# A change to a kernel

A Trainium2 kernel in Tile for eight cores. Each change is traced through the code before it is run; then its result is given, and at the end why.

## The inputs

From the reference program:

~~~python
kernel_name = 'mk_flamingo_gated_d1_seqx_r2_091c78'
~~~

The reference program's inputs, by name, type and shape, before any split over the cores:

~~~text
x: bfloat16 [16, 256, 512]
ctx_1024: bfloat16 [16, 256, 512]
g_xattn: bfloat16 [1]
g_ffn: bfloat16 [1]
L0_xattn_Wq: bfloat16 [512, 512]
L0_xattn_Wk: bfloat16 [512, 512]
L0_xattn_Wv: bfloat16 [512, 512]
L0_xattn_Wo: bfloat16 [512, 512]
L0_xattn_bo: bfloat16 [512]
L0_ffn_router_w: bfloat16 [512, 8]
L0_ffn_w_gate: bfloat16 [8, 512, 256]
L0_ffn_w_up: bfloat16 [8, 512, 256]
L0_ffn_w_down: bfloat16 [8, 256, 512]
L0_ffn_ws_gate: bfloat16 [512, 512]
L0_ffn_ws_up: bfloat16 [512, 512]
L0_ffn_ws_down: bfloat16 [512, 512]
~~~

## The kernel

This version passes the check below.

~~~python
from concourse import mybir, bass
from concourse.libnrt import PhysicalAddress, get_dma_mask_from_physical, logical_to_physical_core_id
from concourse.masks import make_identity
BF = mybir.dt.bfloat16
F32 = mybir.dt.float32
AF = mybir.ActivationFunctionType
ALU = mybir.AluOpType
AX = mybir.AxisListType
SCALE = float(1.0 / (32.0 ** 0.5))
NEG = -1.0e30
def input_shard_spec():
    cores = ("core_a", "core_b", "hbm")
    return {"x": (cores, None, None), "ctx_1024": (cores, None, None)}
def kernel(tc, ins, outs):
    nc = tc.nc
    x, ctx, out = ins["x"], ins["ctx_1024"], outs[0]
    from contextlib import ExitStack
    with ExitStack() as st:
        sb = st.enter_context(tc.sbuf_pool(name="sb", bufs=1))
        wk = st.enter_context(tc.sbuf_pool(name="wk", bufs=2))
        ps = st.enter_context(tc.psum_pool(name="ps", bufs=1))
        def bank(dtype=F32, shape=None, tag="m", bufs=2, name="m"):
            return ps.tile(shape or [128, 512], dtype, tag=tag, bufs=bufs, name=name)
        every = []
        PE = mybir.EngineType.PE
        warm = sb.tile([128, 512], BF, name="warm")
        nc.vector.memset(warm[:], 0.0)
        half = sb.tile([128, 4], F32, name="half")
        nc.vector.memset(half[:], -0.5)
        tdum = sb.tile([128, 1], F32, name="tdum")
        nc.scalar.activation(out=tdum[:], in_=half[:, 0:1], func=AF.Exp)
        ident = sb.tile([128, 128], BF, name="ident")
        make_identity(nc, ident[:])
        maskU = sb.tile([128, 2, 128], BF, name="maskU")
        nc.gpsimd.memset(maskU[:], 0.0)
        nc.gpsimd.affine_select(
            out=maskU[:], in_=maskU[:], pattern=[[0, 2], [-1, 128]], compare_op=ALU.is_ge,
            fill=NEG, base=0, channel_multiplier=1,
        )
        xs = sb.tile([128, 4, 512], BF, name="xs")
        cT = [sb.tile([128, 4, 256], BF, name=f"cT{b}") for b in range(2)]
        xv = x.rearrange("b (t p) d -> p (b t) d", p=128)
        wkq = sb.tile([128, 8, 512], BF, name="wkq", tag="big0")
        wvo = sb.tile([128, 8, 512], BF, name="wvo", tag="big1")
        wT = {"k": wkq[:, 0:4, :], "q": wkq[:, 4:8, :], "v": wvo[:, 0:4, :], "o": wvo[:, 4:8, :]}
        wraw = {"q": sb.tile([128, 4, 512], BF, name="wraw", tag="cw0")[:]}
        gx = sb.tile([128, 2], BF, name="gx")
        bo = sb.tile([128, 512], BF, name="bo")
        rw = sb.tile([128, 4, 8], BF, name="rw")
        wsg = sb.tile([128, 4, 512], BF, name="wsg")
        wsu = sb.tile([128, 4, 512], BF, name="wsu")
        wsd = sb.tile([128, 4, 512], BF, name="wsd")
        cflat = ctx.rearrange("b t d -> (b t) d")
        qv = ins["L0_xattn_Wq"].rearrange("(a p) d -> p a d", p=128)
        nc.sync.dma_start(out=xs[:, 0, :], in_=xv[:, 0, :])
        nc.scalar.dma_start(out=xs[:, 1, :], in_=xv[:, 1, :])
        nc.sync.dma_start_transpose(out=wT["k"][:, :, 0:256], in_=ins["L0_xattn_Wk"][0:256, :])
        nc.sync.dma_start_transpose(out=cT[0][:], in_=cflat[0:256, :])
        nc.scalar.dma_start(out=wraw["q"][:, 0:2, :], in_=qv[:, 0:2, :])
        nc.sync.dma_start_transpose(out=wT["k"][:, :, 256:512], in_=ins["L0_xattn_Wk"][256:512, :])
        nc.scalar.dma_start(out=wraw["q"][:, 2:4, :], in_=qv[:, 2:4, :])
        nc.sync.dma_start_transpose(out=wT["v"], in_=ins["L0_xattn_Wv"][:, :])
        nc.scalar.dma_start(out=xs[:, 2:4, :], in_=xv[:, 2:4, :])
        nc.sync.dma_start_transpose(out=cT[1][:], in_=cflat[256:512, :])
        nc.sync.dma_start_transpose(out=wT["o"], in_=ins["L0_xattn_Wo"][:, :])
        nc.gpsimd.dma_start(out=gx[:, 0:1], in_=ins["g_xattn"].rearrange("(a o) -> a o", a=1).broadcast_to([128, 1]))
        nc.gpsimd.dma_start(out=gx[:, 1:2], in_=ins["g_ffn"].rearrange("(a o) -> a o", a=1).broadcast_to([128, 1]))
        nc.gpsimd.dma_start(out=rw[:], in_=ins["L0_ffn_router_w"].rearrange("(a p) e -> p a e", p=128))
        nc.gpsimd.dma_start(out=bo[:], in_=ins["L0_xattn_bo"].rearrange("(a o) -> a o", a=1).broadcast_to([128, 512]))
        nc.sync.dma_start(out=wsg[:], in_=ins["L0_ffn_ws_gate"].rearrange("(a p) f -> p a f", p=128))
        nc.sync.dma_start(out=wsu[:], in_=ins["L0_ffn_ws_up"].rearrange("(a p) f -> p a f", p=128))
        wg, wu, wd = [], [], []
        for e in range(8):
            g = sb.tile([128, 4, 256], BF, name=f"wg{e}")
            u = sb.tile([128, 4, 256], BF, name=f"wu{e}")
            wg.append(g)
            wu.append(u)
        def load_gu():
            for e in range(8):
                nc.sync.dma_start(out=wg[e][:], in_=ins["L0_ffn_w_gate"][e].rearrange("(a p) f -> p a f", p=128))
                yield 1
                nc.sync.dma_start(out=wu[e][:], in_=ins["L0_ffn_w_up"][e].rearrange("(a p) f -> p a f", p=128))
                yield 1
        gu_loads = load_gu()
        for _ in range(4):
            next(gu_loads)
        for e in range(0, 8, 2):
            wd.append(sb.tile([128, 2, 2, 512], BF, name=f"wd{e}"))
        def load_down():
            nc.gpsimd.dma_start(out=wsd[:], in_=ins["L0_ffn_ws_down"].rearrange("(a p) f -> p a f", p=128))
            for e2 in range(4):
                nc.gpsimd.dma_start(
                    out=wd[e2][:], in_=ins["L0_ffn_w_down"][2 * e2 : 2 * e2 + 2].rearrange("e (a p) d -> p e a d", p=128)
                )
        def evac(out_ap, in_ap, eng):
            if eng == "a":
                nc.scalar.copy(out=out_ap, in_=in_ap)
            else:
                nc.vector.tensor_copy(out=out_ap, in_=in_ap)
        def ln_stats(src, nt, name):
            mv = sb.tile([128, nt, 2], F32, name=f"mv{name}")
            for t in range(nt):
                bs = wk.tile([128, 6], F32, name="bs")
                nc.vector.bn_stats(out=bs[:], in_=src[:, t, :])
                nc.vector.bn_aggr(out=mv[:, t, :], in_=bs[:])
            rs = sb.tile([128, nt], F32, name=f"rs{name}")
            nc.vector.tensor_scalar(out=rs[:], in0=mv[:, :, 1], scalar1=1e-5, scalar2=None, op0=ALU.add)
            nc.gpsimd.tensor_tensor(out=rs[:], in0=rs[:], in1=half[:, 0:nt], op=ALU.pow)
            return mv, rs
        def ln_norm(src, nt, st_, dst):
            mv, rs = st_
            for t in range(nt):
                nc.vector.tensor_scalar(
                    out=dst[:, t, :], in0=src[:, t, :], scalar1=mv[:, t, 0:1], scalar2=rs[:, t : t + 1],
                    op0=ALU.subtract, op1=ALU.mult,
                )
        def transpose_tok(src, dst, eng, tag="m"):
            pt = bank(BF, [128, 4, 256], tag=tag)
            for kd in range(4):
                for t in range(2):
                    nc.tensor.transpose(pt[:, kd, t * 128 : (t + 1) * 128], src[:, t, kd * 128 : (kd + 1) * 128], ident[:])
            for q in range(2):
                evac(dst[q] if isinstance(dst[q], bass.AP) else dst[q][:], pt[:, 2 * q : 2 * q + 2, :], eng[q])
        def transpose_w(n, half_, tag, eng):
            pt = bank(BF, [128, 4, 256], tag=tag)
            for kd in range(4):
                for o in range(2):
                    nc.tensor.transpose(
                        pt[:, kd, o * 128 : (o + 1) * 128], wraw[n][:, 2 * half_ + o, kd * 128 : (kd + 1) * 128], ident[:]
                    )
            dst = wT[n][:, :, half_ * 256 : (half_ + 1) * 256]
            if eng == "b":
                evac(dst[:, 0:2, :], pt[:, 0:2, :], "v")
                evac(dst[:, 2:4, :], pt[:, 2:4, :], "a")
            else:
                evac(dst, pt[:], eng)
            yield 530
        xT = [[sb.tile([128, 2, 256], BF, name=f"xT{b}_{q}") for q in range(2)] for b in range(2)]
        heads = {}
        vA = [sb.tile([128, 2, 16, 33], BF, name=f"vA{b}") for b in range(2)]
        xn = sb.tile([128, 4, 512], BF, name="xn", tag="cw1")
        for b in range(2):
            nc.gpsimd.memset(vA[b][:, :, :, 32:33], 1.0)
        def proj_T(n, b, hp, eng, tag="m", split=False):
            n_og = 1 if split else 2
            for g0 in range(2 * hp, 2 * hp + 2, n_og):
                p = bank(F32, [128, n_og, 256], tag=tag)
                dst = sb.tile([128, n_og, 256], BF, name=f"{n}T{b}_{g0}")
                for o2 in range(n_og):
                    og = g0 + o2
                    for kd in range(4):
                        nc.tensor.matmul(
                            p[:, o2, :], lhsT=wT[n][:, kd, og * 128 : (og + 1) * 128],
                            rhs=cT[b][:, kd, :] if n == "k" else xT[b][kd // 2][:, kd % 2, :],
                            start=(kd == 0), stop=(kd == 3),
                        )
                    heads[n, b, og] = dst[:, o2, :]
                    if o2 < n_og - 1:
                        yield 525
                if n == "k":
                    evac(dst[:], p[:], eng)
                elif eng == "a":
                    nc.scalar.mul(out=dst[:], in_=p[:], mul=SCALE)
                else:
                    nc.vector.tensor_scalar(out=dst[:], in0=p[:], scalar1=SCALE, scalar2=None, op0=ALU.mult)
                yield 525
        def proj_v(b, t, eng, tag="m", h0=0, nh=16):
            p = bank(F32, [128, nh * 32], tag=tag)
            for kd in range(4):
                nc.tensor.matmul(
                    p[:], lhsT=cT[b][:, kd, t * 128 : (t + 1) * 128], rhs=wT["v"][:, kd, h0 * 32 : (h0 + nh) * 32],
                    start=(kd == 0), stop=(kd == 3),
                )
                if kd == 1:
                    yield 33 * nh
            evac(vA[b][:, t, h0 : h0 + nh, 0:32], p[:].rearrange("p (h d) -> p h d", h=nh), eng)
            yield 33 * nh
        def run(g):
            for _ in g:
                pass
        ysb = [sb.tile([128, 2, 512], BF, name=f"ysb{b}") for b in range(2)]
        def att_S(u):
            b, og, hf = u["id"]
            rs = (2 * hf, 2 * hf + 1)
            S = ps.tile([128, 2, 512], F32, tag="s", bufs=2, name="s")
            for i, r in enumerate(rs):
                nc.tensor.matmul(
                    S[:, i, :].rearrange("p (a k) -> p a k", a=4)[:, 0:3:2, :], lhsT=ident[:], rhs=maskU[:],
                    start=True, stop=False, skip_group_check=True,
                )
            for i, r in enumerate(rs):
                sl = slice(32 * r, 32 * r + 32)
                nc.tensor.matmul(
                    S[:, i, 0:128], lhsT=heads["q", b, og][sl, 0:128], rhs=heads["k", b, og][sl, 0:128],
                    start=False, stop=True, tile_position=(32 * r, 0), skip_group_check=True,
                )
            for i, r in enumerate(rs):
                sl = slice(32 * r, 32 * r + 32)
                nc.tensor.matmul(
                    S[:, i, 128:384], lhsT=heads["q", b, og][sl, 128:256], rhs=heads["k", b, og][sl, 0:256],
                    start=False, stop=True, tile_position=(32 * r, 0), skip_group_check=True,
                )
            m0 = wk.tile([128, 2], F32, name="m0", bufs=3)
            m1 = wk.tile([128, 2], F32, name="m1", bufs=3)
            nc.vector.tensor_reduce(out=m0[:], in_=S[:, :, 0:128], axis=AX.X, op=ALU.max, negate=True)
            nc.vector.tensor_reduce(out=m1[:], in_=S[:, :, 128:384], axis=AX.X, op=ALU.max, negate=True)
            E_ = wk.tile([128, 2, 384], BF, name="E_", bufs=4)
            for i in range(2):
                nc.scalar.activation(out=E_[:, i, 0:128], in_=S[:, i, 0:128], func=AF.Exp, bias=m0[:, i : i + 1])
            for i in range(2):
                nc.scalar.activation(out=E_[:, i, 128:384], in_=S[:, i, 128:384], func=AF.Exp, bias=m1[:, i : i + 1])
            u["E"] = E_
        def att_T(u, eng):
            u["P"] = wk.tile([128, 2, 384], BF, name="P", bufs=4)
            if eng == "dma":
                nc.sync.dma_start_transpose(
                    out=u["P"][:].rearrange("p h (c q) -> p (h c) q", c=3), in_=u["E"][:].rearrange("p h k -> p (h k)")
                )
                return
            pp = bank(BF, [128, 2, 384], tag="a")
            for i in range(2):
                for k3 in range(3):
                    nc.tensor.transpose(pp[:, i, k3 * 128 : (k3 + 1) * 128], u["E"][:, i, k3 * 128 : (k3 + 1) * 128], ident[:])
            evac(u["P"][:], pp[:], eng)
        def att_V(u):
            b, og, hf = u["id"]
            P = u["P"]
            Y = bank(F32, [128, 2, 2, 33], tag="a")
            for i in range(2):
                h = og * 4 + 2 * hf + i
                nc.tensor.matmul(Y[:, 0, i, :], lhsT=P[:, i, 0:128], rhs=vA[b][:, 0, h, :], start=True, stop=True)
                nc.tensor.matmul(Y[:, 1, i, :], lhsT=P[:, i, 128:256], rhs=vA[b][:, 0, h, :], start=True, stop=False)
                nc.tensor.matmul(Y[:, 1, i, :], lhsT=P[:, i, 256:384], rhs=vA[b][:, 1, h, :], start=False, stop=True)
            rc = wk.tile([128, 2, 2, 1], F32, name="rc", bufs=3)
            nc.vector.reciprocal(out=rc[:], in_=Y[:, :, :, 32:33])
            nc.vector.tensor_tensor(
                out=ysb[b][:, :, (og * 4 + 2 * hf) * 32 : (og * 4 + 2 * hf + 2) * 32].rearrange("p a (h d) -> p a h d", h=2),
                in0=Y[:, :, :, 0:32], in1=rc[:].broadcast_to([128, 2, 2, 32]), op=ALU.mult,
            )
        tg = sb.tile([128, 2], F32, name="tg")
        xb = sb.tile([128, 4, 512], F32, name="xb", tag="big2")
        tgbo = sb.tile([128, 512], F32, name="tgbo")
        yT = [sb.tile([128, 4, 256], BF, name=f"yT{b}") for b in range(2)]
        x2 = [sb.tile([128, 2, 512], F32, name=f"x2_{b}") for b in range(2)]
        x2n = [sb.tile([128, 2, 512], BF, name=f"x2n{b}") for b in range(2)]
        x2T = [sb.tile([128, 4, 256], BF, name=f"x2T{b}") for b in range(2)]
        wbc = [None, None]
        def post_steps(b):
            keep = {}
            def flip(src, dst):
                if b == 0:
                    transpose_tok(src, [dst[:, 0:2, :], dst[:, 2:4, :]], "aa" if dst is yT[b] else "vv", tag="m")
                else:
                    for t in range(2):
                        nc.sync.dma_start_transpose(out=dst[:, :, t * 128 : (t + 1) * 128], in_=src[:, t, :])
            def s0():
                flip(ysb[b], yT[b])
            def s1(t):
                p = bank(tag="ma"[b])
                for kd in range(4):
                    nc.tensor.matmul(
                        p[:], lhsT=yT[b][:, kd, t * 128 : (t + 1) * 128], rhs=wT["o"][:, kd, :],
                        start=(kd == 0), stop=(kd == 3),
                    )
                nc.vector.scalar_tensor_tensor(
                    out=x2[b][:, t, :], in0=p[:], scalar=tg[:, 0:1], in1=xb[:, 2 * b + t, :], op0=ALU.mult, op1=ALU.add
                )
                if t == 1:
                    keep["ln"] = ln_stats(x2[b], 2, f"f{b}")
            def s1b():
                ln_norm(x2[b], 2, keep["ln"], x2n[b])
            def s2():
                flip(x2n[b], x2T[b])
            wts = sb.tile([128, 2, 8], BF, name=f"wts{b}")
            def s3():
                lp = bank(F32, [128, 2, 8], tag="a")
                for t in range(2):
                    for kd in range(4):
                        nc.tensor.matmul(
                            lp[:, t, :], lhsT=x2T[b][:, kd, t * 128 : (t + 1) * 128], rhs=rw[:, kd, :],
                            start=(kd == 0), stop=(kd == 3),
                        )
                lg = sb.tile([128, 2, 8], F32, name=f"lg{b}")
                nc.vector.tensor_copy(out=lg[:], in_=lp[:])
                srt = sb.tile([128, 2, 8], F32, name=f"srt{b}")
                ew = sb.tile([128, 2, 8], F32, name=f"ew{b}")
                sm = sb.tile([128, 2], F32, name=f"sm{b}")
                for t in range(2):
                    nc.vector.max(out=srt[:, t, :], in_=lg[:, t, :])
                nm = sb.tile([128, 2], F32, name=f"nm{b}")
                nc.vector.tensor_scalar(out=nm[:], in0=srt[:, :, 0], scalar1=-1.0, scalar2=None, op0=ALU.mult)
                for t in range(2):
                    nc.scalar.activation(
                        out=ew[:, t, :], in_=lg[:, t, :], func=AF.Exp, bias=nm[:, t : t + 1], accum_out=sm[:, t : t + 1]
                    )
                keep.update(lg=lg, srt=srt, ew=ew, sm=sm)
            def s3b():
                lg, srt, ew, sm = keep["lg"], keep["srt"], keep["ew"], keep["sm"]
                rsm = sb.tile([128, 2], F32, name=f"rsm{b}")
                nc.vector.reciprocal(out=rsm[:], in_=sm[:])
                for t in range(2):
                    nc.vector.scalar_tensor_tensor(
                        out=ew[:, t, :], in0=lg[:, t, :], scalar=srt[:, t, 5:6], in1=ew[:, t, :], op0=ALU.is_ge, op1=ALU.mult
                    )
                    nc.vector.tensor_scalar(
                        out=wts[:, t, :], in0=ew[:, t, :], scalar1=rsm[:, t : t + 1], scalar2=None, op0=ALU.mult
                    )
                wbc[b] = sb.tile([128, 8, 256], BF, name=f"wbc{b}", tag=f"cw{b}")
            def s4(ep):
                p = bank(F32, [128, 2, 256], tag="a")
                for e2 in range(2):
                    for t in range(2):
                        nc.tensor.matmul(
                            p[:, e2, t * 128 : (t + 1) * 128],
                            lhsT=wts[:, t, ep * 2 + e2 : ep * 2 + e2 + 1].broadcast_to([128, 128]), rhs=ident[:],
                            start=True, stop=True,
                        )
                evac(wbc[b][:, ep * 2 : ep * 2 + 2, :], p[:], "va"[ep % 2])
            return s0, s1, s1b, s2, s3, s3b, s4
        hs = [sb.tile([128, 20, 256], BF, name=f"hs{b}", tag=f"big{3 + b}") for b in range(2)]
        def glu(b, k, tanh, own, pool_scale):
            wg_, wu_, f0, dst, e = (wsg, wsu, 256 * k, 2 * k, None) if k < 2 else (wg[k - 2], wu[k - 2], 0, 2 * k, k - 2)
            if own:
                g = bank(F32, [128, 2, 256])[:]
                u = bank(F32, [128, 2, 256])[:]
            else:
                gu = ps.tile([128, 2, 2, 256], F32, tag="s", bufs=2, name="s")
                g, u = gu[:, 0], gu[:, 1]
            def mm(w_, o, ft):
                fs = slice(f0 + ft * 128, f0 + (ft + 1) * 128)
                for kd in range(4):
                    nc.tensor.matmul(o[:, ft, :], lhsT=w_[:, kd, fs], rhs=x2T[b][:, kd, :], start=(kd == 0), stop=(kd == 3))
            s = wk.tile([128, 2, 256], BF, name="s_act", bufs=3)
            def act():
                if tanh:
                    th = wk.tile([128, 2, 256], F32, name="th", bufs=2)
                    nc.scalar.activation(out=th[:], in_=g, func=AF.Tanh, scale=0.5)
                    return th
                nc.scalar.activation(out=s[:], in_=g, func=AF.Silu)
            mm(wg_, g, 0)
            yield 525
            mm(wg_, g, 1)
            if own:
                th = act()
            yield 525
            mm(wu_, u, 0)
            yield 525
            mm(wu_, u, 1)
            if not own:
                th = act()
            if tanh:
                nc.vector.scalar_tensor_tensor(out=s[:], in0=th[:], scalar=1.0, in1=g, op0=ALU.add, op1=ALU.mult)
            sc = 0.5
            h = hs[b][:, dst : dst + 2, :] if e is None else wk.tile([128, 2, 256], BF, name="h", bufs=3)[:]
            if tanh:
                nc.vector.scalar_tensor_tensor(out=h, in0=u, scalar=sc, in1=s[:], op0=ALU.mult, op1=ALU.mult)
            else:
                nc.vector.tensor_tensor(out=h, in0=u, in1=s[:], op=ALU.mult)
            if e is not None:
                for ft in range(2):
                    (nc.gpsimd if pool_scale else nc.vector).tensor_tensor(
                        out=hs[b][:, dst + ft, :], in0=h[:, ft, :], in1=wbc[b][:, e, :], op=ALU.mult
                    )
            yield 525
        oc = [sb.tile([128, 512 if i < 3 else 256], BF, name=f"oc{i}") for i in range(5)]
        every.extend(sb.tile([128, 7, 512], BF, name=f"ev{c}", tag=f"big{c}") for c in range(3))
        PIECES = ((0, 0, 0, 512), (0, 1, 0, 512), (1, 0, 0, 512), (1, 1, 0, 256), (1, 1, 256, 256))
        def down(k):
            b, t, c0, n = PIECES[k]
            p = bank(F32, [128, n])
            ts_ = slice(t * 128, (t + 1) * 128)
            for j in range(20):
                rhs = wsd[:, j, c0 : c0 + n] if j < 4 else wd[(j - 4) // 4][:, (j - 4) // 2 % 2, (j - 4) % 2, c0 : c0 + n]
                nc.tensor.matmul(p[:], lhsT=hs[b][:, j, ts_], rhs=rhs, start=(j == 0), stop=(j == 19))
                if j % 2 == 1 and j < 19:
                    yield n
            nc.vector.scalar_tensor_tensor(
                out=oc[k][:], in0=p[:], scalar=tg[:, 1:2], in1=x2[b][:, t, c0 : c0 + n], op0=ALU.mult, op1=ALU.add
            )
            yield n
        def chain(*gs):
            for g in gs:
                yield from g
        def call(f, *a):
            f(*a)
            yield 500
        def pump(g, ns):
            while ns > 0:
                got = next(g, None)
                if got is None:
                    return
                ns -= got
        ET = mybir.EngineType
        mctx = tc.manual_schedule(engines={ET.PE, ET.DVE, ET.Activation, ET.Pool})
        mctx.__enter__()
        def heat(n):
            wps = bank()
            for _ in range(n):
                nc.tensor.matmul(wps[:], lhsT=warm[:, 0:128], rhs=warm[:], start=True, stop=True)
        heat(10)
        ln0 = ln_stats(xs[:, 0:2, :], 2, "1a")
        run(proj_T("k", 0, 0, "a"))
        run(transpose_w("q", 0, "m", "a"))
        ln_norm(xs[:, 0:2, :], 2, ln0, xn[:, 0:2, :])
        transpose_tok(xn[:, 0:2, :], xT[0], "vv", tag="m")
        run(proj_T("q", 0, 0, "v", split=True))
        run(transpose_w("q", 1, "a", "a"))
        units = [{"id": (b, og, hf)} for b in range(2) for og in range(4) for hf in range(2)]
        att_S(units[0])
        run(proj_T("k", 0, 1, "a"))
        run(proj_v(0, 0, "a"))
        ln1 = ln_stats(xs[:, 2:4, :], 2, "1b")
        nc.scalar.activation(out=tg[:], in_=gx[:], func=AF.Tanh)
        mctx.__exit__(None, None, None)
        mctx = tc.manual_schedule(engines={ET.PE, ET.Pool, ET.SP})
        mctx.__enter__()
        att_S(units[1])
        run(proj_v(0, 1, "a"))
        fill = chain(
            proj_T("q", 0, 1, "v"), proj_T("k", 1, 0, "a"), call(transpose_tok, xn[:, 2:4, :], xT[1], "vv"),
            proj_T("q", 1, 0, "a"),
        )
        fill2 = chain(proj_v(1, 0, "a"), proj_v(1, 1, "a"), proj_T("k", 1, 1, "a"), proj_T("q", 1, 1, "a"))
        p0 = post_steps(0)
        p1 = post_steps(1)
        moe0 = chain(*[glu(0, k, True, k < 4, True) for k in range(10)])
        BY_PE = (0, 1, 7)
        for i in range(18):
            if i == 6:
                run(fill)
            if i == 10:
                run(fill2)
            if i < 16:
                att_T(units[i], "va"[i % 2] if i in BY_PE else "dma")
            if 4 <= i < 16:
                next(gu_loads, None)
            if i == 2:
                ln_norm(xs[:, 2:4, :], 2, ln1, xn[:, 2:4, :])
            if i + 2 < 16:
                att_S(units[i + 2])
            if i < 6:
                pump(fill, 350)
            elif i in (8, 9):
                pump(fill2, 1050)
            elif i >= 12:
                pump(moe0, 700)
            if i - 1 in BY_PE and i != 8:
                att_V(units[i - 1])
            if i >= 2 and i - 2 not in BY_PE:
                att_V(units[i - 2])
            if i == 0:
                nc.gpsimd.tensor_scalar(out=tgbo[:], in0=bo[:], scalar1=tg[:, 0:1], scalar2=None, op0=ALU.mult)
                for t in range(4):
                    nc.gpsimd.tensor_tensor(out=xb[:, t, :], in0=xs[:, t, :], in1=tgbo[:], op=ALU.add)
            if i < 6:
                pump(fill, 350)
            elif i == 6:
                pump(fill2, 1050)
            elif i == 7:
                pump(fill2, 1050)
                att_V(units[7])
            elif i == 8:
                p0[0]()
            elif i == 9:
                p0[1](0)
                p0[1](1)
            elif i == 10:
                heat(7)
                p0[2]()
            elif i == 11:
                p0[3]()
            elif i == 12:
                p0[4]()
                pump(moe0, 700)
            elif i == 13:
                p0[5]()
                pump(moe0, 700)
            elif i in (14, 15):
                p0[6](2 * (i - 14))
                pump(moe0, 350)
                p0[6](2 * (i - 14) + 1)
                pump(moe0, 350)
            else:
                pump(moe0, 700)
        p1[0]()
        load_down()
        pump(moe0, 4200)
        p1[1](0)
        p1[1](1)
        rest = chain(moe0, down(0), down(1))
        pump(rest, 5200)
        p1[2]()
        p1[3]()
        pump(rest, 4200)
        p1[4]()
        pump(rest, 1050)
        p1[5]()
        pump(rest, 1050)
        for ep in range(4):
            p1[6](ep)
            pump(rest, 500)
        run(rest)
        moe1 = chain(*[glu(1, k, False, False, False) for k in range(10)])
        ov = out.rearrange("(r b) (t p) d -> b t p r d", b=2, t=2)
        every.extend(sb.tile([128, 7, 256], BF, name=f"ev{c}") for c in (3, 4))
        with tc.collective(replica_groups=[list(range(8))], shared_outs=[e[:] for e in every], sems=4) as cc:
            def phys(arm, rank):
                first = arm.logical - arm.logical % 8
                return logical_to_physical_core_id(first + rank, arm.node_id_4, trn_type="TRN2")
            def piece(k, r0, r1):
                b, t, c0, n = PIECES[k]
                return ov[b, t][:, r0:r1, c0 : c0 + n]
            def ship(sem, ks):
                for k in ks:
                    nc.scalar.dma_start(out=piece(k, 0, 1), in_=oc[k][:])
                dsts = [every[k][:] for k in ks]
                for arm in tc.SwitchCoreId([ET.Pool, ET.SP], n=256):
                    rank = arm.logical % 8
                    root = phys(arm, 0)
                    if rank == 0:
                        cc.wait_entry_barrier(synchronizes=dsts)
                        total = sum(
                            bin(get_dma_mask_from_physical(phys(arm, r), root)).count("1") for r in range(1, 8)
                        )
                        cc.wait_inc(cc.sems[sem], total * len(ks), acquire=dsts)
                        for k in ks:
                            nc.sync.dma_start(out=piece(k, 1, 8), in_=every[k][:])
                    else:
                        pa = PhysicalAddress.from_phys(root, node_id=arm.node_id_4)
                        for k in ks:
                            cc.remote_dma(
                                every[k][:, rank - 1, :], oc[k][:], remote_sem=cc.sems[sem],
                                pid=pa.pnc, routing_id=pa.rid,
                                dma_engine_mask=get_dma_mask_from_physical(int(arm.pa.phys), root),
                            )
            pump(moe1, 4200)
            ship(0, [0, 1])
            run(moe1)
            run(down(2))
            ship(1, [2])
            run(down(3))
            ship(2, [3])
            run(down(4))
            ship(3, [4])
        mctx.__exit__(None, None, None)
~~~

## The check

Each version is built for the chip and then run in the instruction-level simulator with its race detector on. The run must end, and the outputs must be finite and agree with the reference within bounds. A version can fail by a data race, a semaphore race, a deadlock, NaN or inf, wrong values, a read of memory that it has not written, or a refusal by the build. The simulator fills memory that was never written with NaN and refuses most reads of bytes that still belong to an earlier tile. Tile gives a tile its slot at its first write; tiles of one tag take their slots in the order in which the code first writes them, while other ready work may be reordered; a deadlock over slots is found when the kernel is built.

## Change 1, to the kernel above

~~~diff
--- before.py
+++ after.py
@@ -144,7 +144,10 @@
         def proj_T(n, b, hp, eng, tag="m", split=False):
             n_og = 1 if split else 2
             for g0 in range(2 * hp, 2 * hp + 2, n_og):
-                p = bank(F32, [128, n_og, 256], tag=tag)
+                if tag == "s":
+                    p = ps.tile([128, 2, 2, 256], F32, tag="s", bufs=3, name="s")[:, 0]
+                else:
+                    p = bank(F32, [128, n_og, 256])[:]
                 dst = sb.tile([128, n_og, 256], BF, name=f"{n}T{b}_{g0}")
                 for o2 in range(n_og):
                     og = g0 + o2
@@ -158,11 +161,11 @@
                     if o2 < n_og - 1:
                         yield 525
                 if n == "k":
-                    evac(dst[:], p[:], eng)
+                    evac(dst[:], p, eng)
                 elif eng == "a":
-                    nc.scalar.mul(out=dst[:], in_=p[:], mul=SCALE)
+                    nc.scalar.mul(out=dst[:], in_=p, mul=SCALE)
                 else:
-                    nc.vector.tensor_scalar(out=dst[:], in0=p[:], scalar1=SCALE, scalar2=None, op0=ALU.mult)
+                    nc.vector.tensor_scalar(out=dst[:], in0=p, scalar1=SCALE, scalar2=None, op0=ALU.mult)
                 yield 525
         def proj_v(b, t, eng, tag="m", h0=0, nh=16):
             p = bank(F32, [128, nh * 32], tag=tag)
@@ -182,7 +185,7 @@
         def att_S(u):
             b, og, hf = u["id"]
             rs = (2 * hf, 2 * hf + 1)
-            S = ps.tile([128, 2, 512], F32, tag="s", bufs=2, name="s")
+            S = ps.tile([128, 2, 512], F32, tag="s", bufs=3, name="s")
             for i, r in enumerate(rs):
                 nc.tensor.matmul(
                     S[:, i, :].rearrange("p (a k) -> p a k", a=4)[:, 0:3:2, :], lhsT=ident[:], rhs=maskU[:],
@@ -217,7 +220,7 @@
                     out=u["P"][:].rearrange("p h (c q) -> p (h c) q", c=3), in_=u["E"][:].rearrange("p h k -> p (h k)")
                 )
                 return
-            pp = bank(BF, [128, 2, 384], tag="a")
+            pp = bank(BF, [128, 2, 384])
             for i in range(2):
                 for k3 in range(3):
                     nc.tensor.transpose(pp[:, i, k3 * 128 : (k3 + 1) * 128], u["E"][:, i, k3 * 128 : (k3 + 1) * 128], ident[:])
@@ -225,7 +228,7 @@
         def att_V(u):
             b, og, hf = u["id"]
             P = u["P"]
-            Y = bank(F32, [128, 2, 2, 33], tag="a")
+            Y = bank(F32, [128, 2, 2, 33])
             for i in range(2):
                 h = og * 4 + 2 * hf + i
                 nc.tensor.matmul(Y[:, 0, i, :], lhsT=P[:, i, 0:128], rhs=vA[b][:, 0, h, :], start=True, stop=True)
@@ -256,7 +259,7 @@
             def s0():
                 flip(ysb[b], yT[b])
             def s1(t):
-                p = bank(tag="ma"[b])
+                p = bank(tag="m")
                 for kd in range(4):
                     nc.tensor.matmul(
                         p[:], lhsT=yT[b][:, kd, t * 128 : (t + 1) * 128], rhs=wT["o"][:, kd, :],
@@ -273,7 +276,7 @@
                 flip(x2n[b], x2T[b])
             wts = sb.tile([128, 2, 8], BF, name=f"wts{b}")
             def s3():
-                lp = bank(F32, [128, 2, 8], tag="a")
+                lp = bank(F32, [128, 2, 8])
                 for t in range(2):
                     for kd in range(4):
                         nc.tensor.matmul(
@@ -307,7 +310,7 @@
                     )
                 wbc[b] = sb.tile([128, 8, 256], BF, name=f"wbc{b}", tag=f"cw{b}")
             def s4(ep):
-                p = bank(F32, [128, 2, 256], tag="a")
+                p = bank(F32, [128, 2, 256])
                 for e2 in range(2):
                     for t in range(2):
                         nc.tensor.matmul(
@@ -324,7 +327,7 @@
                 g = bank(F32, [128, 2, 256])[:]
                 u = bank(F32, [128, 2, 256])[:]
             else:
-                gu = ps.tile([128, 2, 2, 256], F32, tag="s", bufs=2, name="s")
+                gu = ps.tile([128, 2, 2, 256], F32, tag="s", bufs=3, name="s")
                 g, u = gu[:, 0], gu[:, 1]
             def mm(w_, o, ft):
                 fs = slice(f0 + ft * 128, f0 + (ft + 1) * 128)
@@ -399,89 +402,83 @@
                 nc.tensor.matmul(wps[:], lhsT=warm[:, 0:128], rhs=warm[:], start=True, stop=True)
         heat(10)
         ln0 = ln_stats(xs[:, 0:2, :], 2, "1a")
-        run(proj_T("k", 0, 0, "a"))
         run(transpose_w("q", 0, "m", "a"))
         ln_norm(xs[:, 0:2, :], 2, ln0, xn[:, 0:2, :])
         transpose_tok(xn[:, 0:2, :], xT[0], "vv", tag="m")
+        heat(2)
+        run(proj_T("k", 0, 0, "a", tag="s"))
         run(proj_T("q", 0, 0, "v", split=True))
-        run(transpose_w("q", 1, "a", "a"))
         units = [{"id": (b, og, hf)} for b in range(2) for og in range(4) for hf in range(2)]
         att_S(units[0])
+        att_S(units[1])
+        run(transpose_w("q", 1, "m", "a"))
         run(proj_T("k", 0, 1, "a"))
-        run(proj_v(0, 0, "a"))
         ln1 = ln_stats(xs[:, 2:4, :], 2, "1b")
-        nc.scalar.activation(out=tg[:], in_=gx[:], func=AF.Tanh)
         mctx.__exit__(None, None, None)
         mctx = tc.manual_schedule(engines={ET.PE, ET.Pool, ET.SP})
         mctx.__enter__()
-        att_S(units[1])
-        run(proj_v(0, 1, "a"))
-        fill = chain(
-            proj_T("q", 0, 1, "v"), proj_T("k", 1, 0, "a"), call(transpose_tok, xn[:, 2:4, :], xT[1], "vv"),
-            proj_T("q", 1, 0, "a"),
-        )
-        fill2 = chain(proj_v(1, 0, "a"), proj_v(1, 1, "a"), proj_T("k", 1, 1, "a"), proj_T("q", 1, 1, "a"))
+        nc.scalar.activation(out=tg[:], in_=gx[:], func=AF.Tanh)
+        att_S(units[2])
         p0 = post_steps(0)
         p1 = post_steps(1)
-        moe0 = chain(*[glu(0, k, True, k < 4, True) for k in range(10)])
+        OWN = 6
+        blocks = [glu(0, k, True, k < OWN, True) for k in range(10)]
+        moe0 = chain(*blocks[OWN:])
         BY_PE = (0, 1, 7)
         for i in range(18):
-            if i == 6:
-                run(fill)
-            if i == 10:
-                run(fill2)
             if i < 16:
                 att_T(units[i], "va"[i % 2] if i in BY_PE else "dma")
             if 4 <= i < 16:
                 next(gu_loads, None)
-            if i == 2:
+            if i == 1:
+                run(proj_v(0, 1, "v"))
+                run(proj_T("q", 0, 1, "v"))
+            if i + 3 < 16:
+                att_S(units[i + 3])
+            if i == 0:
+                run(proj_v(0, 0, "v"))
+                nc.gpsimd.tensor_scalar(out=tgbo[:], in0=bo[:], scalar1=tg[:, 0:1], scalar2=None, op0=ALU.mult)
+                for t in range(4):
+                    nc.gpsimd.tensor_tensor(out=xb[:, t, :], in0=xs[:, t, :], in1=tgbo[:], op=ALU.add)
+            elif i == 2:
                 ln_norm(xs[:, 2:4, :], 2, ln1, xn[:, 2:4, :])
-            if i + 2 < 16:
-                att_S(units[i + 2])
-            if i < 6:
-                pump(fill, 350)
-            elif i in (8, 9):
-                pump(fill2, 1050)
-            elif i >= 12:
-                pump(moe0, 700)
-            if i - 1 in BY_PE and i != 8:
+                run(proj_T("k", 1, 0, "a"))
+            elif i == 3:
+                transpose_tok(xn[:, 2:4, :], xT[1], "vv")
+            elif i == 4:
+                run(proj_T("q", 1, 0, "a"))
+            elif i == 5:
+                run(proj_v(1, 0, "a"))
+            elif i == 6:
+                run(proj_v(1, 1, "a"))
+            elif i == 7:
+                run(proj_T("k", 1, 1, "a"))
+            elif i == 8:
+                run(proj_T("q", 1, 1, "a"))
+            if i - 1 in BY_PE:
                 att_V(units[i - 1])
             if i >= 2 and i - 2 not in BY_PE:
                 att_V(units[i - 2])
-            if i == 0:
-                nc.gpsimd.tensor_scalar(out=tgbo[:], in0=bo[:], scalar1=tg[:, 0:1], scalar2=None, op0=ALU.mult)
-                for t in range(4):
-                    nc.gpsimd.tensor_tensor(out=xb[:, t, :], in0=xs[:, t, :], in1=tgbo[:], op=ALU.add)
-            if i < 6:
-                pump(fill, 350)
-            elif i == 6:
-                pump(fill2, 1050)
-            elif i == 7:
-                pump(fill2, 1050)
-                att_V(units[7])
-            elif i == 8:
+            if i == 8:
                 p0[0]()
             elif i == 9:
                 p0[1](0)
                 p0[1](1)
             elif i == 10:
-                heat(7)
+                heat(5)
+            elif i == 11:
                 p0[2]()
-            elif i == 11:
-                p0[3]()
-            elif i == 12:
-                p0[4]()
-                pump(moe0, 700)
-            elif i == 13:
-                p0[5]()
-                pump(moe0, 700)
-            elif i in (14, 15):
-                p0[6](2 * (i - 14))
-                pump(moe0, 350)
-                p0[6](2 * (i - 14) + 1)
-                pump(moe0, 350)
-            else:
-                pump(moe0, 700)
+            elif i >= 12:
+                if i == 12:
+                    p0[3]()
+                run(blocks[i - 12])
+                if i == 12:
+                    p0[4]()
+                elif i == 13:
+                    p0[5]()
+                elif i in (14, 15):
+                    p0[6](2 * (i - 14))
+                    p0[6](2 * (i - 14) + 1)
         p1[0]()
         load_down()
         pump(moe0, 4200)
~~~

### Trace

1. Hunks in order.
 - `proj_T`: a `tag == "s"` path takes `[:, 0]` of a `[128, 2, 2, 256]` F32 tile; other tags use `bank(...)` with tag m.
 - `att_S` and non-own `glu`: tag s goes to `bufs=3`.
 - `att_T`, `att_V`, `s1`, `s3`, `s4`: PSUM tag a becomes m.
 - Prologue: k projection is placed after the q transpose, `heat(2)` is added, `att_S(units[1])` and `att_S(units[2])` come earlier, `proj_v(0, ...)` comes later, and the tg Tanh moves to the second manual block.
 - Loop: `fill`/`fill2` become fixed steps; `att_S` runs three units ahead; `att_V(units[7])` moves to i=8; `moe0` is split into `blocks` with `OWN = 6`; `p0` steps are re-timed.

2. PSUM space. Tag m: 2 slots of one 2 KiB bank. Tag s: 3 slots of 4 KiB, so 6 banks. Is tag a still opened anywhere? `transpose_w("q", 1, "m", "a")` passes m as its tag and "a" as its engine; `s1` has `bank(tag="m")`; `transpose_tok` calls pass m or default. No a remains, so 2 + 6 = 8 banks, exactly the eight per partition in the Trainium skill's page "PSUM — Partial Sum Buffer".

3. `proj_T` on tag s. `p` is an AP `[128, 2, 256]` F32, which is 2 KiB, one bank. `p[:, o2, :]` is 256 columns inside it. For `k, 0, 0` the loop is `range(0, 2, 2)`, one trip. `evac(dst[:], p, eng)` reads that AP whole. The two accumulation groups, o2=0 and o2=1, run one after the other in disjoint columns, so the second `start=True` clears bits only after the first group has ended. Shapes and access are legal.

4. Tag s rotation. The order is projk, S0, S1, S2, S3 and so on. Does any tile keep an access that is emitted after a later tile needs its slot? `att_S` emits its reductions and four Exp activations before returning, and `projk` ends in its evac. Every holder's last access precedes the next allocation; no cycle.

5. Heads before scores. Units 0 to 3 use b=0, og 0 and 1, from `proj_T("k", 0, 0, ...)` and `proj_T("q", 0, 0, ..., split=True)`, both earlier. At i=1, `att_S(units[4])` is (0,2,0): k from `proj_T("k", 0, 1, "a")` before the loop, q from `run(proj_T("q", 0, 1, "v"))` a few lines earlier in the same trip; it reads wT["q"] columns 256 and up, filled by `transpose_w("q", 1, ...)`. At i=5, units[8] is (1,0,0): k written at i=2, xT[1] at i=3, q at i=4. At i=9, units[12] is (1,2,0): k at i=7, q at i=8. All keys exist.

6. `att_V` operands. i=1 runs `att_V(units[0])` after proj_v(0,0) at i=0 and proj_v(0,1) at i=1. At i=8 units 7 and 6 run, then `p0[0]()`; units 2 to 5 ran at i=4 to 7. So ysb[0] is full before its flip. vA[1] is written at i=5 and 6, first read at i=10. At i=17 unit 15 runs, then `p1[0]()`. Complete.

7. E_ and P, 4 slots each. E(i+3) needs a free slot, and E(i-1)'s reader `att_T(units[i-1])` was emitted a trip earlier. P(i) needs one too, and P(i-4) was read by att_V at i-2 or earlier. These close.

8. tg. Tanh is emitted before the loop; `tgbo` reads it at i=0 and `s1` at i=9. xb is written at i=0. Fine.

9. The MoE blocks against `wbc`. For k ≥ 2, `glu` sets `e = k - 2` and ends with `nc.gpsimd.tensor_tensor(out=hs..., in0=h[:, ft, :], in1=wbc[b][:, e, :], op=ALU.mult)`. Who writes wbc[0] first? The tile is created in `s3b` (`wbc[b] = sb.tile(..., tag=f"cw{b}")`), and its only writer is `s4`: `evac(wbc[b][:, ep * 2 : ep * 2 + 2, :], p[:], ...)`.
 - i=12: `p0[3]()`, then blocks[0] (k=0, e None), then `p0[4]()`.
 - i=13: blocks[1] (k=1, e None), then `p0[5]()`, which creates wbc[0] without writing it.
 - i=14: `run(blocks[i - 12])` runs blocks[2] to its end: k=2, e=0, so both `ft` trips read `wbc[0][:, 0, :]`. Only afterwards come `p0[6](0)` and `p0[6](1)`, which write experts 0 to 3.
 
 So the read of expert 0 is emitted before any write of that tile.

10. Did the old code have the same order? Each glu yields four times 525, and `pump(..., 700)` takes two yields. At old i=14 the first pump carried block 2 only through its two gate halves; `p0[6](0)` came next, and the Pool multiply fell in the fourth segment, after it. `run` removes that interleaving.

11. Can the dependency tracking repair it? Dependencies follow emission order: the later evac would be a write after the read, so it may only come after. Moreover Pool and PE are in the manual schedule, and the s4 matmuls follow block 2's matmuls on PE. Nothing supplies the value first. wbc[0] shares tag cw0 with `wraw["q"]`, so the bytes are another tile's or unowned; the tile has no slot until its first write.

12. Remaining trips. i=15: blocks[3], e=1, written by ep=0 at i=14. i=16: e=2, from ep=1. i=17: e=3, from ep=1. Blocks 6 to 9 use e=4 to 7, from ep=2 and 3 at i=15. Only e=0 is out of order.

13. Tag m in the tail, now that lp and the s4 tiles share it with `down`. Pump 5200 takes 8 yields of moe0 and 2 of down(0). Pump 4200 takes 9 yields: 8 end down(0), 1 opens down(1). down(1) then holds one m slot through `p1[4]`, s4(0), s4(1) and s4(2), ending at the pump after s4(2). Those tiles each finish at once and can pass the other slot along if slots come from a free pool. A strict rotation would put s4(0) behind down(1), whose remaining matmuls come later on PE: a possible deadlock. Allocation from a free pool leaves this open only as a lesser risk.

14. Weighing. The read in step 9 exists on every schedule: `blocks[2]` multiplies by `wbc[0][:, 0, :]` before `p0[6](0)` writes it. The slot question in step 13 is only possible, and a build refusal of the unwritten operand would be another form of the same fault. The forecast is a read of memory not yet written, or still another tile's.

Verdict before the run: it reads memory that it has not written, or goes out of bounds (chance of passing: 4 in 100).

### Result

The version read memory that it had not written, or went out of bounds.

~~~text
concourse.bass_interp.WorkerFailure: Worker process crashed during simulation: 1 (exit code 1), 2 (exit code 1), 3 (exit code 1), 4 (exit code 1), 5 (exit code 1), 6 (exit code 1), 7 (exit code 1), 8 (exit code 1)
Worker 1 raised RuntimeError: Attempt to read data for sbuf tensor wbc0_971 (id: 180) accessed memory that's potentially conflicting with
- wraw_124 (line 46, id: 16)
(The other workers' errors are in this exception's `raised`, and on stderr.)
~~~

## Trying a fix

Step 9 found it: `run(blocks[i - 12])` at i=14 reads `wbc0_971` before `p0[6](0)` writes it, and tag cw0 still belongs to `wraw_124`. The repair must emit the expert weights before that multiply; moving the broadcasts keeps the whole-block schedule.

~~~diff
--- before.py
+++ after.py
@@ -472,4 +472,7 @@
                 if i == 12:
                     p0[3]()
+                elif i in (14, 15):
+                    p0[6](2 * (i - 14))
+                    p0[6](2 * (i - 14) + 1)
                 run(blocks[i - 12])
                 if i == 12:
@@ -477,7 +480,4 @@
                 elif i == 13:
                     p0[5]()
-                elif i in (14, 15):
-                    p0[6](2 * (i - 14))
-                    p0[6](2 * (i - 14) + 1)
         p1[0]()
         load_down()
~~~

At i=14 both broadcasts now precede block 2, so experts 0 to 3 are written first; `s3b` made `wts` and the tile at i=13, and every later block already follows its writer. No tile or slot is added, and each broadcast tile in tag m ends in its own evac. The remaining risk is the tail, where `lp` and the second batch's broadcasts share m's two slots with `down(1)`; a free pool serves them. Chance of passing: 88 in 100.

The patched version passed the check.

The pass bears out that the read of expert 0 before its broadcast was the fault, and shows that the build finds no slot deadlock in the tail; the patched version was not run on a chip. The patch cures the fault. It gives up block 2's place ahead of the first two broadcasts on PE. At i=15 the move was not needed: block 3 reads only expert 1, written at i=14, so that trip could have kept its order. At i=14 only `p0[6](0)` had to move, since block 4 is the first to read what `p0[6](1)` writes.

## Why change 1 failed

The deciding rule is the check's: most reads of bytes that are still an earlier tile's are refused, a Pool multiply's among them, and a tile gets its slot only at its first write. In the first kernel `pump(moe0, 700)` at i=14 stopped after two yields, so the broadcast of expert 0 came before the multiply. A chip would be harmed: by the code's order the read precedes the write, so expert 0's term would be scaled by leftover bytes, likely Wq's (not run).

The trace in hindsight. Step 9 decided it, by following `run(blocks[i - 12])` to its last operand, and step 11 named the shared tag and the tile that the message then showed. Step 10's two yields per 700, step 12's expert order and step 13's counts of 10 and 9 yields hold. Step 13's doubt about m slots rested on how slots are handed out. The patched version has the same tail, so its build settles that no deadlock arises there; tag m's new uses stand in it too.

To carry over. When interleaved pumping of a generator is replaced by running each block whole, find each block's reads of tiles that are written outside it and check that their writers are emitted before that block, starting with the first block that reads a tile filled in steps.
